# A change to a kernel

A Trainium2 kernel in raw Bass. Each change is traced through the code before it is run; then its result is given, and at the end why.

## The inputs

From the reference program:

~~~python
kernel_name = 'mk_adaln_d2_jaxref_r8_3e0628'
~~~

The reference program's inputs, by name, type and shape:

~~~text
L0_attn_x: float32 [8, 512, 128]
L0_attn_w: float32 [128]
L0_attn_u: float32 [128]
L0_attn_time_mix_k: float32 [1, 1, 128]
L0_attn_time_mix_v: float32 [1, 1, 128]
L0_attn_time_mix_r: float32 [1, 1, 128]
L0_attn_Wk: float32 [128, 128]
L0_attn_Wv: float32 [128, 128]
L0_attn_Wr: float32 [128, 128]
L0_attn_Wo: float32 [128, 128]
L0_ffn_weight: float32 [128, 128]
L0_ffn_bias: float32 [128]
L0_c: float32 [8, 128]
L0_wmod: float32 [128, 768]
L1_attn_w_cq: float32 [128, 96]
L1_attn_g_qnorm: float32 [96]
L1_attn_w_dq_nope: float32 [96, 512]
L1_attn_w_dq_rope: float32 [96, 1024]
L1_attn_w_ckv: float32 [128, 32]
L1_attn_g_kvnorm: float32 [32]
L1_attn_w_dk_nope: float32 [32, 512]
L1_attn_w_dv: float32 [32, 512]
L1_attn_w_krope: float32 [128, 64]
L1_attn_w_imp: float32 [128, 1]
L1_attn_w_selk: float32 [128, 1536]
L1_attn_w_selv: float32 [128, 512]
L1_attn_w_wink: float32 [128, 1536]
L1_attn_w_winv: float32 [128, 512]
L1_attn_w_gate: float32 [128, 3]
L1_attn_w_proj: float32 [512, 128]
L1_ffn_wf: float32 [128, 128]
L1_ffn_uf: float32 [128, 128]
L1_ffn_bf: float32 [128]
L1_ffn_wi: float32 [128, 128]
L1_ffn_ui: float32 [128, 128]
L1_ffn_bi: float32 [128]
L1_ffn_wc: float32 [128, 128]
L1_ffn_uc: float32 [128, 128]
L1_ffn_bc: float32 [128]
L1_ffn_wo: float32 [128, 128]
L1_ffn_uo: float32 [128, 128]
L1_ffn_bo: float32 [128]
L1_ffn_in_c: float32 [128]
L1_c: float32 [8, 128]
L1_wmod: float32 [128, 768]
~~~

## The kernel

This version passes the check below. Parts that the changes do not touch are left out, as marked.

~~~python
from contextlib import ExitStack
import concourse.bass as bass
import numpy as np
from concourse import mybir
ALU = mybir.AluOpType
ACT = mybir.ActivationFunctionType
F32 = mybir.dt.float32
BF16 = mybir.dt.bfloat16
FP16 = mybir.dt.float16
FP8 = mybir.dt.float8e4
AX_X = mybir.AxisListType.X
ds = bass.ds
P = 128
B, T = 8, 512
NT = T // P
# ... lines 16 to 28 left out
WIDE = [("c", 2 * B), ("vecs", 11), ("gap", 31), ("ident", P), ("wkT", P), ("wvT", P), ("wrT", P), ("woT", P), ("ffn", P),
# ... lines 30 to 60 left out
def group_tasks(q, g, last=False, first=False):
# ... lines 62 to 97 left out
        before = [] if tasks is START else START if tasks is FIRST else START + FIRST
# ... lines 99 to 110 left out
        self.first, self.last = tasks is FIRST, tasks is LAST
# ... lines 112 to 120 left out
    def at(self, step, who=None):
# ... lines 122 to 147 left out
        self.eng, self.sem, self.base, self.n, self.total = eng, sem, 0, 0, 0
# ... lines 149 to 161 left out
    def settle(self, n=None):
        self.eng.wait_ge(self.sem, self.base + (self.n if n is None else n))
def build(nc, wide_d, mods_d, lat_d, x_d, out_d):
    with ExitStack() as ctx:
        def sb(name, shape, dt=F32):
            return ctx.enter_context(nc.sbuf_tensor(name, shape, dt))
        def sem(name):
            return ctx.enter_context(nc.semaphore(name))
        bank = [ctx.enter_context(nc.psum_tensor(f"bank{n}", [P, 512], F32)) for n in range(8)]
# ... lines 171 to 177 left out
        X = sb("X", [P, B * T])
# ... lines 179 to 245 left out
        rw = cv(T)
        wog = cv(P)
# ... lines 248 to 250 left out
        x1 = cv(2, NT, P)
# ... lines 252 to 294 left out
        st6, mv, rstd = few(NT, 6), few(NT, 2), few(NT)
        st6a, mva = few(NT, 6), few(NT, 2)
        st6b, mvb = few(NT, 6), few(NT, 2)
# ... lines 298 to 304 left out
        nm2 = few(16)
        l2 = few(16)
        gmx = few(HALF_B)
        gsm = few(HALF_B)
        m8 = few(8)
        nwn = cst[:, 0:1]
        wn = cst[:, 1:2]
        hbf = cst[:, 2:3]
        hbi = cst[:, 3:4]
        mhalf = cst[:, 4:12]
        mone = cst[:, 12:16]
        s_mods = sem("mods_loaded")
        s_wide = sem("weights_loaded")
        s_late = sem("attention_weights_loaded")
        s_x = sem("x_loaded")
        s_dve = sem("dve_steps")
        s_pool = sem("pool_steps")
        s_set = sem("pool_setup_done")
        s_lws = sem("latent_weights_scaled")
        s_scr = sem("scores_copied")
        s_x0 = sem("first_x_loaded")
        s_gt = sem("output_gates_in_psum")
        s_gproj = sem("output_gates_ready")
        s_tc = sem("silu_tanh")
        s_silu = sem("silu_ready")
        s_modc = sem("modc_in_psum")
        s_rows = sem("modrow_in_psum")
        s_rowsa = sem("modrow_read_by_act")
        s_ew = sem("exp_w")
        s_setup = sem("dve_setup_done")
        s_var = sem("variance_ready")
        s_rstd = sem("rstd_ready")
        s_var1 = sem("input_moments_ready")
        s_var2 = sem("ffn_moments_ready")
        s_var3 = sem("output_moments_ready")
        s_dev1 = sem("input_deviation_ready")
        s_dev2 = sem("ffn_deviation_ready")
        s_dev3 = sem("output_deviation_ready")
        s_z = sem("z_ready")
        s_zT = sem("zT_in_psum")
        s_h = sem("h_ready")
        s_k = sem("k_in_psum")
        s_v = sem("v_in_psum")
# ... lines 348 to 353 stand in the diff
        s_tr = sem("tanh_r_ready")
        s_rw = sem("rwkv_ready")
        s_wog = sem("gated_wo_ready")
        s_wdg = sem("gated_wd_ready")
        s_y = sem("attn0_in_psum")
        s_n2 = sem("ffn_normed")
        s_h2m = sem("ffn_norm_modulated")
        s_codes = sem("ffn_codes_ready")
        s_xd = sem("xd_ready")
        s_xdT = sem("xdT_in_psum")
        s_xdTr = sem("xdT_read")
        s_ffn = sem("ffn0_in_psum")
        s_z3 = sem("z3_ready")
        s_z3T = sem("z3T_in_psum")
        s_h3 = sem("h3_ready")
        s_sc = sem("scores_in_psum")
        s_rank = sem("rank_ready")
        s_rankT = sem("rankT_in_psum")
        s_ge = sem("gate_exps")
        s_gs = sem("gate_shifted")
        s_hTc = sem("hTc_ready")
        s_zc = sem("zc_ready")
        s_projg = sem("gated_proj_ready")
        s_rr = sem("rms_ready")
        s_nq = sem("normed_latents_ready")
        s_kr = sem("shared_key_rotated")
        s_rope = sem("rotated_ready")
        s_ksd = sem("selected_keys_ready")
        s_krA = sem("shared_key_moved_even")
        s_krB = sem("shared_key_moved_odd")
        s_ksm = sem("selected_keys_moved")
        s_lq = sem("rotated_queries_moved")
        s_lx = sem("rotated_keys_moved")
        s_ln = sem("q_and_latent_parts_moved")
        s_lk = sem("window_parts_moved")
        s_qk = sem("scores_ready")
        s_seen = sem("scores_seen")
        s_max = sem("row_max_ready")
        s_p = sem("probs_ready")
        s_pT = sem("probsT_in_psum")
        s_pa = sem("probsT_moved_by_act")
        s_pd = sem("probsT_moved_by_dve")
        s_pv = sem("half_pv_done")
# ... lines 397 to 430 left out
        def _(sp):
            c_at = WIDE_AT["ident"][0] + P
# ... lines 433 to 437 left out
            for b in range(B):
                sp.dma_start(X[:, b * T:(b + 1) * T].rearrange("p (j c) -> p j c", c=P), xv[:, b]).then_inc(s_x if b else s_x0, 16)
# ... lines 440 to 514 left out
        def _(pool):
# ... lines 516 to 528 left out
            def deviation(b, n, seen, moments, used, made):
                pool.wait_ge(seen, b + 1)
                step(pool.tensor_tensor(vpe, moments[:, :, 1], epsc[:, 0], ALU.add))
                step(pool.tensor_tensor(nmean, moments[:, :, 0], mone, ALU.mult))
# ... lines 533 to 539 left out
            def gate_wo(b):
                if b > 0:
                    pool.wait_ge(s_y, b)
                pool.tensor_tensor(wog, w("woT"), modrow[:, b % 2, 0], ALU.mult).then_inc(s_wog, 1)
            def gate_ffn(b):
                if b > 0:
                    pool.wait_ge(s_ffn, b)
# ... lines 547 to 555 left out
            def modulate_ffn(b):
# ... lines 557 to 561 left out
                pool.tensor_tensor(h2, h2, modrow[:, b % 2:b % 2 + 1, 1].to_broadcast([P, NT, P]), ALU.add).then_inc(s_h2m, 1)
            def rope(turn, kind, k):
# ... lines 564 to 579 left out
                pool.tensor_tensor(stX2, rt[0], rt[1], ALU.add).then_inc(s_rope, 1)
                pool.wait_ge(s_rope, use + 1)
            def shared_key(turn, moved):
# ... lines 583 to 588 left out
                pool.tensor_tensor(stX1[0:ROPE], rt[2][0:ROPE], rt[3][0:ROPE], ALU.add).then_inc(s_kr, 1)
                pool.wait_ge(s_kr, turn.nb + 1)
            def rms(turn):
                pool.wait_ge(s_ga, turn.read("cqkv"))
                step(pool.tensor_tensor(rr, ss, epsc[:, 1:3], ALU.add))
# ... lines 594 to 610 left out
            def norm_out(b):
                pool.wait_ge(s_var, b + 1)
                step(pool.tensor_tensor(vpe, mv[:, :, 1], epsc[:, 0], ALU.add))
# ... lines 614 to 618 left out
            for b in range(-2, B + 2):
# ... lines 620 to 623 left out
                if 0 <= b < B:
                    deviation(b, 1, s_var2, mvb, s_n2, s_dev2)
# ... lines 626 to 629 left out
                if 0 <= b - 1 < B:
                    deviation(b - 1, 2, s_var3, mv, s_z3, s_dev3)
                if 0 <= b < B:
                    modulate_ffn(b)
                if 0 <= b + 1 < B:
                    pool.wait_ge(s_rowsa, b + 2)
# ... lines 636 to 696 left out
        def _(act):
            A = act.activation
            act.wait_ge(s_mods, 32)
            A(silt, w("c"), ACT.Tanh, scale=0.5).then_inc(s_tc, 1)
            act.wait_ge(s_wide, 16)
            A(nwn, vec("w"), ACT.Exp).then_inc(s_ew, 1)
            def row_read(b):
                act.wait_ge(s_rows, b + 1)
                if b > 1:
                    act.wait_ge(s_wdg, b - 1)
                A(modrow[:, b % 2].rearrange("p a c -> p (a c)"), bank[4][:], ACT.Copy).then_inc(s_rowsa, 1)
            def output_gates(n):
                act.wait_ge(s_gt, n + 1)
                A(garow1[:, n * HALF_B:(n + 1) * HALF_B].rearrange("p b c -> p (b c)"), bank[7][:], ACT.Copy).then_inc(s_gproj, 1)
            def normed(dst, src, n):
                for j in range(NT):
                    last = A(dst[:, j], src(j), ACT.Identity, scale=devs[:, n, j:j + 1], bias=moves[:, n, j:j + 1])
                return last
            def rows(b):
                return lambda j: X[:, b * T + j * P:b * T + (j + 1) * P]
            def normed_mix(b):
                act.wait_ge(s_dev1, b + 1)
                if b > 0:
                    act.wait_ge(s_zT, b)
                normed(z, rows(b), 0).then_inc(s_z, 1)
            def mix_input(b):
                act.wait_ge(s_zT, b + 1)
                if b > 0:
                    act.wait_ge(s_r, b)
                A(hA[:, 1:T + 1], bank[0][:], ACT.Identity, bias=modc[:, 0, b:b + 1], scale=modc[:, 1, b:b + 1]).then_inc(s_h, 1)
            def receptance(b):
                act.wait_ge(s_r, b + 1)
                if b > 0:
                    act.wait_ge(s_rw, b)
                A(tr, bank[3][:], ACT.Tanh, scale=0.5).then_inc(s_tr, 1)
            def exponentials(b):
                act.wait_ge(s_qd, b + 1)
                if b > 0:
                    act.wait_ge(s_den, b)
                A(ex[:, 0], qd, ACT.Relu, scale=-1.0, bias=nu[:])
                A(ex[:, 1], qd, ACT.Relu, scale=-1.0, bias=wn)
                A(ex[:, 2], qd, ACT.Relu, bias=vec("u"))
                A(ex[:, 3], qd, ACT.Relu, bias=nwn).then_inc(s_arg, 1)
# ... lines 740 to 746 stand in the diff
                normed(h2, lambda j: x1[:, b % 2, j], 1).then_inc(s_n2, 1)
            def ffn_input(b):
                act.wait_ge(s_xdT, b + 1)
                if b > 0:
# ... lines 751 to 756 stand in the diff
                normed(z3, rows(b), 2).then_inc(s_z3, 1)
            def attention_input(b):
                act.wait_ge(s_z3T, b + 1)
                A(HT[:, b * T:(b + 1) * T], bank[0][:], ACT.Identity, bias=modc[:, 6, b:b + 1],
                  scale=modc[:, 7, b:b + 1], accum_out=hsum[:, b:b + 1]).then_inc(s_h3, 1)
            def positive(sem_, value):
                if not (isinstance(value, int) and value <= 0):
                    act.wait_ge(sem_, value)
            def read(turn, name, k):
                act.wait_ge(s_g, turn.filled(name, k))
                G, p, g = bank[7], turn.p0 + k, turn.g(k)
                if name == "kr":
                    if not turn.tasks is START:
                        act.wait_ge(s_rope, (turn.p0 + 3) * 2)
                    A(rt[0][0:ROPE], G[0:ROPE], ACT.Copy)
                    last = A(rt[1][0:ROPE], G[ROPE:P], ACT.Copy)
                elif name[0] == "x":
                    positive(s_rope, p * 2 + (name[2] == "k"))
                    if name == "x1q" and g == 0:
                        act.wait_ge(s_kr, turn.nb + 1)
                    last = A(rt[int(name[1]) - 1], G[:], ACT.Copy)
                elif name in ("nq", "nk1"):
                    positive(s_ln, (p * 2 + (name == "nk1")) * (16 * HG))
                    last = A(stN, G[:], ACT.Copy)
                elif name == "nk3":
                    positive(s_lk, p * (16 * HG))
                    last = A(stM, G[:], ACT.Copy)
                elif name in ("vw", "vl"):
                    positive(s_pv, (p - 1) * (2 * GR))
                    last = A(V[int(name == "vw")][g % 2].rearrange("p t c -> p (t c)"), G[:], ACT.Copy)
                elif name == "sel":
                    last = A(sel4, G[:, 0:KEEP], ACT.Identity,
                             bias=modc[:, 6, ds(turn.nb, 1)], scale=modc[:, 7, ds(turn.nb, 1)])
                elif name == "cqkv":
                    if not turn.tasks is START:
                        act.wait_ge(s_c, turn.nb)
                    A(lat.rearrange("p j c -> p (j c)"), G[:], ACT.Copy)
                    for j in range(NT):
                        for a, (lo, hi) in enumerate(((0, QL), (QL, P))):
                            at = slice(j * P + lo, j * P + hi)
                            last = A(latT[:, at], G[:, at], ACT.Square, accum_out=ss[:, a, j:j + 1])
                elif name == "nqT":
                    last = A(latT, G[:], ACT.Copy)
                elif name == "z3T":
                    last = A(HT[:, (B - 1) * T:], G[:], ACT.Identity, bias=modc[:, 6, B - 1:B],
# ... lines 802 to 806 left out
                elif name == "vs":
                    for j in range(HG):
                        q = slice(j * KEEP, (j + 1) * KEEP)
                        last = A(vsbd[q, :, j], G[q, 0:NG * VH].rearrange("p (g v) -> p g v", g=NG), ACT.Copy)
                elif name == "z4T":
                    last = A(HT[:, ds(turn.b * T, T)], G[:], ACT.Identity, bias=modc[:, 9, ds(turn.b, 1)],
                             scale=modc[:, 10, ds(turn.b, 1)])
                else:
# ... lines 815 to 818 left out
                    last = A(gate, G[:], ACT.Tanh, bias=bias, scale=scale)
                last.then_inc(s_ga, 1)
            def attend(turn):
                n_units, u0 = len(turn.units), turn.u0
                for s in range(turn.n1):
# ... lines 824 to 828 left out
                    if turn.first and s in (2, 16):
# ... lines 830 to 832 left out
                        A(mine, mine, ACT.Exp, scale=1.0 / T).then_inc(s_ge, 1)
                    k = s - T_LAG
                    if turn.n0 <= k < n_units and MOVER[turn.units[k][3][0]] == "act":
                        act.wait_ge(s_pT, u0 + (k + 1))
                        positive(s_pv, turn.half_free(k))
                        A(turned(turn, k), turned_bank(turn, k), ACT.Copy).then_inc(s_pa, 1)
                    if s < n_units:
                        q, h, a, tiles = turn.units[s]
                        act.wait_ge(s_max, u0 + (s + 1))
                        at_p = 0
                        for t, n, _ in laid(tiles):
                            c = turn.col(s, t)
                            here = Pb[:, s % 4, at_p:at_p + n]
                            done = A(here, here, ACT.Exp, bias=nmax[:, c:c + 1], scale=-1.0, accum_out=lsum[:, c:c + 1])
                            at_p += n
                        done.then_inc(s_p, 1)
                    r, late, known = turn.rows(s, MOVE)
                    if known and late == 0:
                        act.wait_ge(s_sp, turn.r0 + (r + 1))
                        positive(s_nrm, turn.r0 + r)
                        A(ivT, bank[6][:], ACT.Copy).then_inc(s_iv, 1)
                    if s < n_units and s % GU == 13:
                        act.wait_ge(s_s2m, turn.p0 + (s // GU + 1))
                        A(p2, p2, ACT.Exp).then_inc(s_p2, 1)
            start = Turn(START)
            def slot(b, where):
                name = SLOTS.get((b, where))
                if name and READER.get(name, "act") == "act":
                    read(start, name, 0)
            normed_mix(0)
            act.wait_ge(s_setup, 1)
            for b in range(-2, B + 1):
                if b == -1:
                    exponentials(0)
                    row_read(0)
                if 0 < b + 2 < B:
                    normed_mix(b + 2)
                if 0 <= b - 2 < B:
                    normed_attention(b - 2)
                if 0 <= b + 2 < B:
                    mix_input(b + 2)
                if 0 < b < B:
                    row_read(b)
                if 0 <= b < 2:
                    output_gates(b)
                slot(b - 1, "end")
                slot(b, "top")
                if 0 <= b - 2 < B:
                    attention_input(b - 2)
                if 0 < b + 1 < B:
                    exponentials(b + 1)
# ... lines 884 to 892 stand in the diff
            for i in range(B - 1):
                attend(Turn(FULL, i))
            turn = Turn(LAST, B - 1)
            attend(turn)
            for name in TAIL:
                if READER.get(name, "act") == "act":
                    read(turn, name, 0)
            for n, (gate, bias, scale) in enumerate(((gf, hbf, 0.5), (gi, hbi, 0.5), (gg, vec("bc"), 1.0))):
                act.wait_ge(s_tg, n + 1)
                A(gate, bank[n][:], ACT.Tanh, bias=bias, scale=scale).then_inc(s_tga, 1)
            for b in range(B):
                act.wait_ge(s_op, b + 1)
                if b >= 4:
                    act.wait_ge(s_hg, b - 3)
                A(ho[:, b % 4], bank[out_bank[b]][:], ACT.Tanh, bias=vec("bo")).then_inc(s_ho, 1)
        @block.vector
        def _(v):
            step = Steps(v, s_dve)
            TS, TT, STT, CP = v.tensor_scalar, v.tensor_tensor, v.scalar_tensor_tensor, v.tensor_copy
            def relay():
                step.settle()
                CP(cells[:, 1:2], cells[:, 0:1])
            def moments(src, part, out):
                for j in range(NT):
                    last = v.bn_stats(part[:, j], src(j))
                step(last)
                step.settle()
                for j in range(NT):
                    last = v.bn_aggr(out[:, j], part[:, j])
                return last
            def stats(src):
                for j in range(NT):
                    last = v.bn_stats(st6[:, j], src(j))
                step(last)
                relay()
                for j in range(NT):
                    last = v.bn_aggr(mv[:, j], st6[:, j])
                last.then_inc(s_var, 1)
            def quantise(b, src):
                nb = NT * P // MXB
                blocks = src.rearrange("p (n m) -> p n m", m=MXB)
                step(v.tensor_reduce(mxs_(nb), blocks, AX_X, ALU.max, apply_absolute_value=True))
                step.settle()
# ... lines 936 to 942 left out
                TT(codes, blocks, mxi_(nb, 1).to_broadcast([P, nb, MXB]), ALU.mult, saturate=False).then_inc(s_codes, 1)
            def quantise_weight():
# ... lines 945 to 961 left out
                step(TT(q8[:, 0:P], wT, xd[:, 3], ALU.mult, saturate=False))
                relay()
                step(TT(wdT, q8[:, 0:P], xd[:, 2], ALU.mult))
# ... lines 965 to 970 left out
            def gate_fix(x, ta, tb):
# ... lines 972 to 976 left out
                step(STT(x, ta, -1.0, tb, ALU.add, ALU.mult))
            def tile(b, j):
                return X[:, ds(b * T + j * P, P)]
            def norm_mix(b):
# ... lines 981 to 986 left out
                moments(lambda j: tile(b, j), st6a, mva).then_inc(s_var1, 1)
            v.wait_ge(s_tc, 1)
            step(STT(silt, silt, 1.0, w("c"), ALU.add, ALU.mult))
# ... lines 990 to 995 left out
            for n, (name, share) in enumerate((("wkT", "tmk"), ("wvT", "tmv"), ("wrT", "tmr"))):
# ... lines 997 to 1000 left out
                step(TT(wpast[:, n], wpast[:, n], w(name), ALU.subtract))
# ... lines 1002 to 1009 left out
            for n in (1, 4, 7, 10):
                step(TS(modc[:, n], modc[:, n], 1.0, None, ALU.add))
# ... lines 1012 to 1014 left out
            step(TS(brow, modc[:, 5], vec("b0"), None, ALU.mult))
            step.settle()
            CP(cells[:, 1:2], cells[:, 0:1]).then_inc(s_setup, 1)
            def latent_weights():
                v.wait_ge(s_late, 32)
                step(TS(LW[0:QL, 0:DQ_N], LW[0:QL, 0:DQ_N], LW[0:QL, DQ_N:LAT_N], (QL / QD) ** 0.5, ALU.mult, ALU.mult))
                step(TS(LW[QL:P, 0:KV_N], LW[QL:P, 0:KV_N], LW[QL:P, DQ_N:LAT_N], float(KVL) ** 0.5, ALU.mult, ALU.mult))
                step(TS(w("kr"), w("kr"), 1.0 / HEADS, None, ALU.mult))
                step(TS(w("krsw", 0, HALF), w("krsw", 0, HALF), -1.0 / HEADS, None, ALU.mult))
                step(TS(w("krsw", HALF, HALF), w("krsw", HALF, HALF), 1.0 / HEADS, None, ALU.mult))
                step.settle()
                CP(cells[:, 1:2], cells[:, 0:1]).then_inc(s_lws, 1)
            def maxima(b):
                v.wait_ge(s_k, b + 1)
                step(v.tensor_tensor_scan(pp[:, 1:T + 1], wn.to_broadcast([P, T]), bank[1][:], -1e38, ALU.add, ALU.max))
                step.settle()
                if b > 0:
                    v.wait_ge(s_exp, b)
                TT(qd, bank[1][:], pp[:, 0:T], ALU.subtract).then_inc(s_qd, 1)
            def summed(b):
                v.wait_ge(s_exp, b + 1)
                v.wait_ge(s_v, b + 1)
                step(TT(ev, ex[:, 1], bank[2][:], ALU.mult))
                TT(num, ex[:, 0], bank[2][:], ALU.mult).then_inc(s_vr, 1)
                step(v.tensor_tensor_scan(bb[:, 1:T + 1], ex[:, 3], ex[:, 1], 0.0, ALU.mult, ALU.add))
                step.settle()
                step(v.tensor_tensor_scan(aa[:, 1:T + 1], ex[:, 3], ev, 0.0, ALU.mult, ALU.add))
                step(TT(den, ex[:, 2], bb[:, 0:T], ALU.mult))
                step.settle()
                step(TT(num2, ex[:, 2], aa[:, 0:T], ALU.mult))
                step.settle()
                v.wait_ge(s_vr, b + 1)
                step(TT(num, num, num2, ALU.add))
                TT(den, den, ex[:, 0], ALU.add).then_inc(s_den, 1)
            def inverse(b):
                v.wait_ge(s_den, b + 1)
                step(v.reciprocal(den, den))
            def weighted(b):
                step.settle()
                step(TT(num, num, den, ALU.mult))
                step.settle()
                v.wait_ge(s_tr, b + 1)
                if b > 0:
# ... lines 1058 to 1075 stand in the diff
                step(CP(stat1[:, b * NT:(b + 1) * NT, 0], mv[:, :, 0]))
                step(CP(stat1[:, b * NT:(b + 1) * NT, 1], devs[:, 2]))
            def norm_latents(b):
                v.wait_ge(s_rr, b + 1)
                rb = rr.rearrange("p a (j o) -> p a j o", o=1)
                TT(lat[:, :, 0:QL], lat[:, :, 0:QL], rb[:, 0].to_broadcast([P, NT, QL]), ALU.mult)
                TT(lat[:, :, QL:P], lat[:, :, QL:P], rb[:, 1].to_broadcast([P, NT, KVL]), ALU.mult).then_inc(s_nq, 1)
            def scores_copied():
                v.wait_ge(s_sc, HALF_B)
                step(CP(top, bank[5][:]))
                CP(marked, bank[5][:]).then_inc(s_scr, 1)
            def top_found():
                step.settle()
                step(v.max(m8, marked))
            def top_marked():
                step.settle()
                step(v.match_replace(marked, m8, marked, -3e38))
            def top_flagged():
                step.settle()
                step(TT(marked, top, marked, ALU.not_equal))
            def top_counted():
                step.settle()
                step(v.tensor_tensor_scan(top, one[:].to_broadcast([P, T]), marked, 0.0, ALU.mult, ALU.add))
            def top_ranked():
                step.settle()
                TT(top, top, marked, ALU.mult).then_inc(s_rank, 1)
            def tokens(b, j):
                return TS(zc[:, j], X[:, ds(b * T + j * P, P)], stat1[:, ds(b * NT + j, 1), 0],
                          stat1[:, ds(b * NT + j, 1), 1], ALU.subtract, ALU.mult)
            def pick(b, j):
                return TS(onehot[:, j], w("iota"), rankT[:, j, ds(b, 1)], None, ALU.is_equal)
            def read(turn, name, k):
                v.wait_ge(s_g, turn.filled(name, k))
                G = bank[7]
                if name == "o2":
                    v.wait_ge(s_nrm, (turn.p0 + k) * GR + 1)
                    TT(ocT, ocT, G[:], ALU.add).then_inc(s_gd, 1)
                    v.wait_ge(s_gd, turn.read("o2", k))
                elif name == "s2":
                    v.transpose(p2, G[:]).then_inc(s_gd, 1)
                elif name == "score":
                    step(CP(top, G[:]))
                    CP(marked, G[:]).then_inc(s_gd, 1)
                    v.wait_ge(s_gd, turn.read("score"))
                elif name == "gates":
# ... lines 1121 to 1125 left out
                    TT(mine, mine, gmx.rearrange("p (b o) -> p b o", o=1).to_broadcast([P, HALF_B, 3]), ALU.subtract).then_inc(s_gs, 1)
# ... lines 1127 to 1131 left out
                elif name == "op":
                    TT(X[:, ds(turn.b * T, T)], X[:, ds(turn.b * T, T)], G[:], ALU.add).then_inc(s_gd, 1)
                else:
# ... lines 1135 to 1137 left out
                    step(TT(ksp[:, 1], kp[:, 1], cosk, ALU.mult))
                    step(TT(kst, kp[:, 2], sink, ALU.mult))
                    step.settle()
                    step(TT(ksp[:, 1], ksp[:, 1], kst, ALU.subtract))
                    step.settle()
                    step(TT(ksp[:, 2], kp[:, 1], sink, ALU.mult))
                    step(TT(kst, kp[:, 2], cosk, ALU.mult))
                    CP(ksp[:, 0], kp[:, 0]).then_inc(s_gd, 1)
                    step.settle()
                    TT(ksp[:, 2], ksp[:, 2], kst, ALU.add).then_inc(s_ksd, 1)
            def normed_out(b):
                v.wait_ge(s_rstd, b + 1)
                v.wait_ge(s_ksm, (b + 1 if isinstance(b, int) else b + 2) * (16 * 3 * HG))
                for j in range(NT):
                    made = TS(z4[:, j], X[:, ds(b * T + j * P, P)], mv[:, j, 0:1], rstd[:, j:j + 1], ALU.subtract, ALU.mult)
                made.then_inc(s_z4, 1)
            def cell_forget(seen, count):
                v.wait_ge(seen, count)
                step(STT(gf, gf, 1.0, c_st, ALU.add, ALU.mult))
            def cell_input():
                return step(STT(gi, gi, 1.0, gg, ALU.add, ALU.mult))
            def cell_sum(before):
                step.settle(before)
                return step(TT(gf, gf, gi, ALU.add))
# ... lines 1162 to 1164 left out
            def attend(turn):
# ... lines 1166 to 1170 left out
                def selected_shifted(q):
# ... lines 1172 to 1174 left out
                    TT(p2v, p2v, nm2.rearrange("p (n o) -> p n o", o=1).to_broadcast([P, 16, KEEP]), ALU.add).then_inc(s_s2m, 1)
                def selected_sums(q):
                    v.wait_ge(s_p2, p0 + (q + 1))
                    mark["l2"] = step(v.tensor_reduce(l2, p2v, AX_X, ALU.add))
# ... lines 1179 to 1202 left out
                def row_normed(r):
# ... lines 1204 to 1208 left out
                    TT(wcT if a else ocT, bank[5][:], ivT, ALU.mult).then_inc(s_nrm, 1)
                def row_added(r):
                    q, a = divmod(r, GR)
                    if a == 1:
                        v.wait_ge(s_nrm, r0 + (r + 1))
                        TT(ocT, ocT, wcT, ALU.add).then_inc(s_comb, 1)
                        v.wait_ge(s_comb, p0 + (q + 1))
                for s in range(turn.n1):
# ... lines 1217 to 1219 left out
                    if s < n_units:
# ... lines 1221 to 1226 left out
                        for t, n, at in laid(tiles):
                            c = turn.col(s, t)
                            last = v.tensor_tensor_reduce(Pb[:, s % 4, at_p:at_p + n],
                                                          bank[turn.score_bank(s)][:, at:at + n],
                                                          w("mask", T - n), -1.0, 3e38, ALU.add, ALU.min, nmax[:, c:c + 1])
# ... lines 1232 to 1285 left out
                    if g == 0 and not turn.first:
                        if at == 0:
                            step(CP(gtc[:, 1], gates[:, ds(turn.nb, 1)].rearrange("p b n -> p (b n)")))
                        if at == 9:
                            v.wait_ge(s_gd, turn.read("op", q - 1))
                            CP(cells[:, 1:2], cells[:, 0:1])
                            stats(lambda j: X[:, ds(turn.b * T + j * P, P)])
# ... lines 1293 to 1303 left out
            for b in range(-2, B + 1):
                if b == 7:
                    read(start, "rank", 0)
                    for j in range(NT):
                        last = pick(0, j)
                    last.then_inc(s_zc, 1)
                if 0 <= b < B:
                    summed(b)
                if 0 <= b + 1 < B:
                    maxima(b + 1)
                if 0 <= b < B:
                    inverse(b)
                if 0 <= b - 1 < B:
                    quantised_ffn(b - 1)
                if 0 <= b < B:
                    weighted(b)
                if b == 7:
                    read(start, "ks", 0)
                if b == 4:
                    norm_latents(0)
                if b == 6:
                    scores_copied()
                    v.wait_ge(s_scr, 1)
                    for n in range(KEEP // 8):
                        top_found()
                        top_marked()
                    top_flagged()
                    top_counted()
                    top_ranked()
                    for j in range(NT):
                        tokens(0, j)
                if b == 0:
                    latent_weights()
                if b == -1:
                    norm_mix(1)
                if 1 < b + 3 < B:
                    norm_mix(b + 3)
                if 0 <= b < B:
                    norm_ffn(b)
                if 0 <= b - 2 < B:
                    keep_moments(b - 2)
                if b == -2:
                    quantise_weight()
                if 0 <= b - 1 < B:
# ... lines 1348 to 1353 stand in the diff
                mine = gates[:, half * HALF_B:(half + 1) * HALF_B]
                v.wait_ge(s_ge, half + 1)
                step(v.tensor_reduce(gsm, mine, AX_X, ALU.add))
                step.settle()
                step(v.reciprocal(gsm, gsm))
                step.settle()
                step(TT(mine, mine, gsm.rearrange("p (b o) -> p b o", o=1).to_broadcast([P, HALF_B, 3]), ALU.mult))
                if half == 0:
                    step.settle()
                    step(CP(gtc[:, 1], gates[:, 0]))
            attend(Turn(FIRST))
            TS(c_st, vec("in_c").to_broadcast([P, T]), 1.0, None, ALU.mult).then_inc(s_c, 1)
            step.settle()
            step.end_part()
            for i in range(B - 1):
                step.loop(i, STEPS_C)
                step(CP(gtc[:, 0], gates[:, ds(i, 1)].rearrange("p b n -> p (b n)")))
                attend(Turn(FULL, i))
            step.end_loop(B - 1)
            step(CP(gtc[:, 0], gates[:, B - 1]))
            turn = Turn(LAST, B - 1)
            attend(turn)
            read(turn, "op", NG - 2)
            v.wait_ge(s_gd, turn.read("op", NG - 2))
            CP(cells[:, 1:2], cells[:, 0:1])
            stats(lambda j: X[:, ds((B - 1) * T + j * P, P)])
            normed_out(B - 1)
            cell_forget(s_tga, 1)
            v.wait_ge(s_tga, 3)
            cell_new(cell_sum(cell_input()))
            v.wait_ge(s_c, B + 1)
            def out_gated(b):
                v.wait_ge(s_ho, b + 1)
                if b >= 4:
                    v.wait_ge(s_oT, b - 3)
                TS(hg[:, b % 4], ho[:, b % 4], modc[:, 11, b:b + 1], None, ALU.mult).then_inc(s_hg, 1)
            def out_added(b):
                v.wait_ge(s_oT, b + 1)
                TT(ob[:, b].rearrange("p j c -> p (j c)"), X[:, b * T:(b + 1) * T], bank[out_bank[b]][:], ALU.add).then_inc(s_ob, 1)
            for b in range(B + 2):
                if b < B:
                    out_gated(b)
                if b >= 2:
                    out_added(b - 2)
        @block.tensor
        def _(pe):
            MM = pe.matmul
            ident = w("ident")
            pe.wait_ge(s_silu, 1)
            for l in range(2):
                for n in range(6):
                    last = MM(bank[0][:, (6 * l + n) * B:(6 * l + n + 1) * B], wmod[:, l, n * P:(n + 1) * P],
                              silu[:, l * B:(l + 1) * B], start=True, stop=True)
            last.then_inc(s_modc, 1)
            pe.wait_ge(s_setup, 1)
            def spread_rows(dst, columns):
                for n, column in enumerate(columns):
                    last = MM(dst[:, n * P:(n + 1) * P], column.to_broadcast([P, P]), ident, start=True, stop=True)
# ... lines 1412 to 1418 stand in the diff
                    pe.wait_ge(s_gproj, n)
                spread_rows(bank[7], [modc[:, 8, b:b + 1] for b in range(n * HALF_B, (n + 1) * HALF_B)]).then_inc(s_gt, 1)
            def turn(dst, src):
                for j in range(NT):
                    last = pe.transpose(dst[:, j * P:(j + 1) * P], src[:, j], ident)
                return last
            def turn_input(b):
                pe.wait_ge(s_z, b + 1)
                if b > 0:
                    pe.wait_ge(s_h, b)
                if b > 3:
                    pe.wait_ge(s_xdTr, b - 3)
                turn(bank[0], z).then_inc(s_zT, 1)
            def project_key(b):
                pe.wait_ge(s_h, b + 1)
                if b > 0:
                    pe.wait_ge(s_qd, b)
                MM(bank[1][:], w("wkT"), hA[:, 1:T + 1], start=True, stop=False)
                MM(bank[1][:], wpast[:, 0], hA[:, 0:T], start=False, stop=True).then_inc(s_k, 1)
            def project_value(b):
                if b > 0:
                    pe.wait_ge(s_vr, b)
                MM(bank[2][:], w("wvT"), hA[:, 1:T + 1], start=True, stop=False)
                MM(bank[2][:], wpast[:, 1], hA[:, 0:T], start=False, stop=True).then_inc(s_v, 1)
            def project_receptance(b):
                if b > 0:
                    pe.wait_ge(s_tr, b)
# ... lines 1446 to 1455 stand in the diff
                if b > 0:
                    pe.wait_ge(s_h3, b)
                else:
# ... lines 1459 to 1467 stand in the diff
                    last = MM(bank[6][:, j * P:(j + 1) * P], xdT[:, j * P:(j + 1) * P], wdg, start=False, stop=(j == NT - 1))
                last.then_inc(s_ffn, 1)
            def turn_attention(b):
                pe.wait_ge(s_z3, b + 1)
                pe.wait_ge(s_h, min(b + 5, B))
                pe.wait_ge(s_xdTr, b + 1)
                turn(bank[0], z3).then_inc(s_z3T, 1)
            def score(dst, b):
                pe.wait_ge(s_h3, b + 1)
                at = b % HALF_B * NOPE
                return MM(dst[at:at + NOPE], w("imp").to_broadcast([P, NOPE]), HT[:, b * T:(b + 1) * T], start=True, stop=True)
            def project(dst, name, g):
                if name == "nk1":
                    return MM(dst[:], LW[QL:P, g * P:(g + 1) * P], latT[QL:P], start=True, stop=True)
                part = {"n": 0, "1": 1, "2": 2}[name[0] if name[0] == "n" else name[1]]
                col = (part * NG + g) * P
                if name.endswith("q"):
                    return MM(dst[:], LW[0:QL, col:col + P], latT[0:QL], start=True, stop=True)
                return MM(dst[:], w("wink", col, P), hTc, start=True, stop=True)
            def fill(turn, name, k):
                n = turn.index[name, k]
                if n > 0:
                    _, before, kb = turn.tasks[n - 1]
                    pe.wait_ge(s_gd if READER.get(before) else s_ga, turn.read(before, kb))
                elif turn.tasks is not START:
                    pe.wait_ge(s_ga, turn.act0)
                    pe.wait_ge(s_gd, turn.dve0)
                G, g, p = bank[7], turn.g(k), turn.p0 + k
                if name == "kr":
                    MM(G[0:ROPE], w("kr"), hTc, start=True, stop=True)
                    last = MM(G[ROPE:P], w("krsw"), hTc, start=True, stop=True)
                elif name == "rank":
                    pe.wait_ge(s_rank, 2 if turn.first else 1)
                    for j in range(NT):
                        last = pe.transpose(G[:, j * P:(j + 1) * P], top[:, j * P:(j + 1) * P], ident)
                elif name == "z3T":
                    pe.wait_ge(s_z3, B)
                    last = turn4(G, z3)
                elif name == "score":
                    for b in range(HALF_B, B):
                        last = score(G, b)
                elif name == "gates":
                    half = turn.first * HALF_B
                    pe.wait_ge(s_h3, half + HALF_B)
                    for n in range(3):
                        last = MM(G[:, n * HALF_B:(n + 1) * HALF_B], w("gate", n, 1).to_broadcast([P, P]), hsum[:, half:half + HALF_B],
                                  start=True, stop=True)
                elif name == "sel":
                    pe.wait_ge(s_zc, turn.nb + 1)
                    for j in range(NT):
                        last = MM(G[:, 0:KEEP], zc[:, j], onehot[:, j], start=(j == 0), stop=(j == NT - 1))
                elif name == "ks":
                    for c in range(3 * NG):
                        last = MM(G[:, c * KEEP:(c + 1) * KEEP], w("selk", c * P, P), sel4, start=True, stop=True)
                elif name == "cqkv":
                    pe.wait_ge(s_hTc, turn.nb + 1)
                    for j in range(NT):
                        last = MM(G[:, j * P:(j + 1) * P], hTc[:, j * P:(j + 1) * P], w("cqkv"), start=True, stop=True)
# ... lines 1526 to 1528 left out
                elif name == "vs":
                    for j in range(HG):
                        mine = w("selv").rearrange("p (g j v) -> p g j v", g=NG, j=HG)[:, :, j]
                        last = MM(G[j * KEEP:(j + 1) * KEEP, 0:NG * VH].rearrange("p (g v) -> p g v", g=NG), sel4, mine,
                                  start=True, stop=True)
                elif name == "vw":
                    for t in range(NT):
                        last = MM(G[:, t * P:(t + 1) * P], hTc[:, t * P:(t + 1) * P], w("winv", g * P, P),
                                  start=True, stop=True)
                elif name == "vl":
                    for t in range(NT):
                        last = MM(G[:, t * P:(t + 1) * P], latT[QL:P, t * P:(t + 1) * P],
                                  LW[QL:P, HEADS * VH + g * P:HEADS * VH + (g + 1) * P], start=True, stop=True)
                elif name == "s2":
                    if g == 0:
                        pe.wait_ge(s_ksm, turn.nb * (16 * 3 * HG) + 16 * 3 * HG)
                    for j in range(HG):
                        last = MM(G[j * KEEP:(j + 1) * KEEP], KS[0:QD, g, j], Qb[g % 2][0:QD, j], start=True, stop=True)
                elif name == "o2":
                    pe.wait_ge(s_p2t, p + 1)
                    last = MM(G[:], vsbd[:, g].rearrange("p j v -> p (j v)"), p2T, start=True, stop=True)
                elif name == "op":
# ... lines 1551 to 1553 left out
                    for t in range(NT):
                        last = MM(G[:, t * P:(t + 1) * P], ocT[:, (NT - 1 - t) * P:(NT - t) * P], projg[:, g],
# ... lines 1556 to 1559 left out
                elif name in ("gf", "gi", "gc"):
                    pe.wait_ge(s_c, turn.b + 1)
                    MM(G[:], w(f"w{name[1]}T"), HT[:, ds(turn.b * T, T)], start=True, stop=False)
                    last = MM(G[:], w(f"u{name[1]}T"), c_st, start=False, stop=True)
# ... lines 1564 to 1567 left out
            def attend(turn):
                n_units, u0, p0 = len(turn.units), turn.u0, turn.p0
                def values(r, low):
# ... lines 1571 to 1583 left out
                    for c in range(top + 1):
                        n = P if c == top else 2 * P
                        for h in range(HG):
                            rows = slice(h * VH, (h + 1) * VH)
                            last = MM(bank[5][rows, low * 2 * P:low * 2 * P + n], V[a][turn.g(q) % 2][:, c, rows],
                                      PT[low][:, h, c * 2 * P:c * 2 * P + n], start=(c == 0), stop=(c == top))
                    last.then_inc(s_pv, 1)
                def spread(r):
# ... lines 1592 to 1595 left out
                    for n in range(NT):
                        last = pe.transpose(bank[6][:, n * P:(n + 1) * P], ivX[:, n * P:(n + 1) * P], ident)
                    last.then_inc(s_sp, 1)
                for s in range(turn.n1):
                    if s < n_units:
# ... lines 1601 to 1617 left out
                        for t, n, at in laid(tiles):
                            last = MM(B_[:, at:at + n], query(t), Kb[a][g % 2][0:QD, h, 0:n], start=True, stop=True)
# ... lines 1620 to 1628 left out
                    if turn.n0 <= k < n_units:
# ... lines 1630 to 1638 left out
                        for n, c in enumerate(order):
                            last = pe.transpose(bank[3 + k % 2][:, n * P:(n + 1) * P], Pb[:, k % 4, c * P:(c + 1) * P], ident)
# ... lines 1641 to 1683 left out
            def gate_past(n, name):
                MM(bank[n][:], w(f"u{name}T"), c_st, start=True, stop=False)
            def gate_now(n, name):
                MM(bank[n][:], w(f"w{name}T"), HT[:, (B - 1) * T:], start=False, stop=True).then_inc(s_tg, 1)
            def out_first(b):
                MM(bank[out_bank[b]][:], w("wo2T"), HT[:, b * T:(b + 1) * T], start=True, stop=False)
            def out_cell(b):
                MM(bank[out_bank[b]][:], w("uoT"), c_st, start=False, stop=True).then_inc(s_op, 1)
            def out_turned(b):
                pe.wait_ge(s_hg, b + 1)
                for j in range(NT):
                    last = pe.transpose(bank[out_bank[b]][:, j * P:(j + 1) * P], hg[:, b % 4, j * P:(j + 1) * P], ident)
# ... lines 1696 to 1772 left out
~~~

## The check

Each version is built for the chip and then run in the instruction-level simulator with its race detector on. The run must end, and the outputs must be finite and agree with the reference within bounds. A version can fail by a data race, a semaphore race, a deadlock, NaN or inf, wrong values, a read of memory that it has not written, or a refusal by the build. The simulator fills memory that was never written with NaN and refuses most reads of bytes that still belong to an earlier tile. The race detector takes semaphore waits and drains, with what follows from them, as order. Queue order serves between TensorE's matmuls and transposes, except in the row-tile case below; on another engine it does not order a compute instruction's write after an earlier compute instruction's read, whatever the distance. It also counts as data races, when nothing orders them, two engines on one PSUM bank and 32-partition quadrant, reads included; two matmuls from different row tiles of one tiling mode into one bank and quadrant; and two Pool instructions in which different Q7 cores both read or both write the same 16 partitions, the cores being counted from each operand's start partition. A wait on an engine's compute instruction covers its earlier compute instructions. Most reads of SBUF or PSUM bytes last written under another tensor's name are refused, padding included.

## Change 1, to the kernel above

~~~diff
--- before.py
+++ after.py
@@ -348,6 +348,8 @@
         s_r = sem("r_in_psum")
         s_qd = sem("key_gap_ready")
         s_den = sem("denominator_summed")
+        s_x1 = sem("x1_kept")
+        s_x2 = sem("x2_kept")
         s_arg = sem("exponents_ready")
         s_exp = sem("exps_ready")
         s_vr = sem("v_read")
@@ -740,7 +742,16 @@
                 act.wait_ge(s_arg, b + 1)
                 A(ex[:, 0:2], ex[:, 0:2], ACT.Exp, scale=-1.0)
                 A(ex[:, 2:4], ex[:, 2:4], ACT.Exp, scale=-1.0).then_inc(s_exp, 1)
+            def keep_ffn(b):
+                act.wait_ge(s_y, b + 1)
+                if b > 1:
+                    act.wait_ge(s_ffn, b - 1)
+                A(x1[:, b % 2].rearrange("p a c -> p (a c)"), bank[4][:], ACT.Copy).then_inc(s_x1, 1)
+            def keep_attention(b):
+                act.wait_ge(s_ffn, b + 1)
+                A(X[:, b * T:(b + 1) * T], bank[6][:], ACT.Copy).then_inc(s_x2, 1)
             def normed_ffn(b):
+                act.wait_ge(s_x1, b + 1)
                 act.wait_ge(s_dev2, b + 1)
                 if b > 0:
                     act.wait_ge(s_codes, b)
@@ -751,6 +762,7 @@
                     act.wait_ge(s_ffn, b)
                 A(xdT, bank[0][:], ACT.Copy).then_inc(s_xdTr, 1)
             def normed_attention(b):
+                act.wait_ge(s_x2, b + 1)
                 act.wait_ge(s_dev3, b + 1)
                 if b > 0:
                     act.wait_ge(s_z3T, b)
@@ -884,9 +896,13 @@
                 if 0 <= b + 1 < B:
                     receptance(b + 1)
                 slot(b, "mid")
+                if 0 <= b < B:
+                    keep_ffn(b)
                 if 0 <= b - 1 < B:
                     ffn_input(b - 1)
                 slot(b, "out")
+                if 0 <= b - 1 < B:
+                    keep_attention(b - 1)
                 if 0 <= b < B:
                     normed_ffn(b)
             attend(Turn(FIRST))
@@ -1058,18 +1074,13 @@
                     v.wait_ge(s_y, b)
                 STT(rw, tr, 1.0, num, ALU.add, ALU.mult).then_inc(s_rw, 1)
             def norm_ffn(b):
-                v.wait_ge(s_y, b + 1)
-                kept = x1[:, b % 2]
-                step(TT(kept.rearrange("p a c -> p (a c)"), X[:, b * T:(b + 1) * T], bank[4][:], ALU.add))
-                step.settle()
-                moments(lambda j: kept[:, j], st6b, mvb).then_inc(s_var2, 1)
+                v.wait_ge(s_x1, b + 1)
+                moments(lambda j: x1[:, b % 2, j], st6b, mvb).then_inc(s_var2, 1)
             def quantised_ffn(b):
                 v.wait_ge(s_h2m, b + 1)
                 quantise(b, h2.rearrange("p a c -> p (a c)"))
             def norm_attention(b):
-                v.wait_ge(s_ffn, b + 1)
-                step(TT(X[:, b * T:(b + 1) * T], x1[:, b % 2].rearrange("p a c -> p (a c)"), bank[6][:], ALU.add))
-                step.settle()
+                v.wait_ge(s_x2, b + 1)
                 moments(lambda j: tile(b, j), st6, mv).then_inc(s_var3, 1)
             def keep_moments(b):
                 v.wait_ge(s_z3, b + 1)
@@ -1348,6 +1359,7 @@
                     norm_attention(b - 1)
             read(start, "gates", 0)
             step.settle()
+            v.wait_ge(s_x2, B)
             v.wait_ge(s_h3, B - 1)
             v.wait_ge(s_pool, STEPS_POOL_A)
             def gates_normed(half):
@@ -1412,7 +1424,7 @@
                 return last
             def rows(b):
                 if b > 0:
-                    pe.wait_ge(s_var2, b)
+                    pe.wait_ge(s_x1, b)
                 spread_rows(bank[4], [modc[:, n, b:b + 1] for n in range(2, 6)]).then_inc(s_rows, 1)
             def output_gates(n):
                 if n > 0:
@@ -1446,10 +1458,12 @@
                 MM(bank[3][:], w("wrT"), hA[:, 1:T + 1], start=True, stop=False)
                 MM(bank[3][:], wpast[:, 2], hA[:, 0:T], start=False, stop=True).then_inc(s_r, 1)
             def project_out(b):
+                pe.wait_ge(s_rowsa, b + 1)
+                MM(bank[4][:], ident, X[:, b * T:(b + 1) * T], start=True, stop=False)
                 pe.wait_ge(s_rw, b + 1)
                 pe.wait_ge(s_wog, b + 1)
                 for j in range(NT):
-                    last = MM(bank[4][:, j * P:(j + 1) * P], rw[:, j * P:(j + 1) * P], wog, start=True, stop=True)
+                    last = MM(bank[4][:, j * P:(j + 1) * P], rw[:, j * P:(j + 1) * P], wog, start=False, stop=(j == NT - 1))
                 last.then_inc(s_y, 1)
             def ffn(b):
                 pe.wait_ge(s_xd, b + 1)
@@ -1459,9 +1473,11 @@
                     pe.wait_ge(s_h, 4)
                 turn(bank[0], xd).then_inc(s_xdT, 1)
                 if b > 0:
-                    pe.wait_ge(s_var3, b)
+                    pe.wait_ge(s_x2, b)
                 MM(bank[6][:].rearrange("p (j c) -> p j c", c=P), brow[:, b:b + 1].to_broadcast([P, P]),
                    ident.rearrange("p (o c) -> p o c", o=1).to_broadcast([P, NT, P]), start=True, stop=False)
+                pe.wait_ge(s_x1, b + 1)
+                MM(bank[6][:], ident, x1[:, b % 2].rearrange("p a c -> p (a c)"), start=False, stop=False)
                 pe.wait_ge(s_xdTr, b + 1)
                 pe.wait_ge(s_wdg, b + 1)
                 for j in range(NT):
~~~

### Trace

1. The diff, hunk by hunk.
 - Semaphores: adds `s_x1` and `s_x2`.
 - ACT helpers: `keep_ffn` copies bank 4 to `x1[b % 2]`, and `keep_attention` copies bank 6 to `X`. `normed_ffn` and `normed_attention` gain waits.
 - ACT loop: places the two helpers.
 - DVE: `norm_ffn` and `norm_attention` lose their PSUM adds, each with a step and a settle, and wait on the new semaphores.
 - DVE tail: adds `v.wait_ge(s_x2, B)`.
 - PE `rows`: `s_var2` becomes `s_x1`.
 - PE `project_out`: an identity matmul of `X` opens bank 4, and the four products accumulate.
 - PE `ffn`: `s_var3` becomes `s_x2`; an identity matmul of `x1` joins bank 6.

2. Arithmetic and flags in bank 4. `MM(bank[4][:], ident, X[...], start=True, stop=False)` computes ident.T @ X, which is X, over 128 x 512 fp32, exactly one 2 KiB bank. It clears the bits of the whole bank and sets them on all 512 columns. The four products, 128 columns each, carry `start=False`, so each adds to its quarter. By the Trainium skill's PSUM page, a matmul without the first flag adds where the bit is set. Result: X + rw.T·wog, the old sum. No other bank 4 write is printed between opener and products.

3. Bank 6. The `brow` matmul starts the bank over 4 x 128 columns, the identity matmul adds `x1` over 512, and the four `xdT` products add. `keep_attention` then copies brow + x1 + products, which is what the removed DVE add formed. The operands are fp32 SBUF on 128 partitions, legal for TensorE, and ACT reading PSUM and writing fp32 SBUF is legal. Only summation order changes; a quantised code could move at a rounding edge, a small risk to the bounds.

4. Who wrote `X` before PE reads it? PE has no `s_x` wait in `project_out`. `turn_input(b)` waits `s_z, b + 1`; z comes from ACT reading `X` after `s_dev1`, which follows Pool's `s_var1` wait, which follows DVE's `norm_mix(b)`. The key and receptance that feed `rw` require `turn_input(b)`, but the identity matmul stands before the `s_rw` wait. The new `pe.wait_ge(s_rowsa, b + 1)` helps independently: for b >= 1 ACT runs `normed_mix(b + 1)`, and earlier `normed_mix(b)`, before `row_read(b)`; `row_read(0)` follows `normed_mix(0)`. The load is therefore ordered by that wait.

5. Bank 4 turnover. `row_read(b)` reads it, and PE waits `s_rowsa, b + 1` before the opener. `keep_ffn(b)` waits `s_y, b + 1`. `rows(b + 1)` waits `s_x1, b + 1`, after that read. For b = 0, 4, 7 the counts are (1,1,1), (5,5,5), (8,8, no next row). DVE has left the bank. No conflict in these uses.

6. Bank 6 turnover. `ffn(b)` waits `s_x2, b` before `brow`, so `keep_attention(b-1)` has finished. Last trip: `ffn(7)` waits 7, and `keep_attention(7)` in ACT trip b = 8 makes 8. `z3T` waits `s_z3, B`, which the `s_x2` wait in `normed_attention(7)` precedes.

7. `x1` slots. `keep_ffn(2)` overwrites slot 0 and waits `s_ffn, 1`, so PE's read in `ffn(0)` is over. DVE's read precedes `s_var2`, then Pool's `s_dev2`, then `normed_ffn(0)`. ACT's own read in `normed_ffn(0)` precedes `s_n2`, the modulation, codes, `xd` and so `s_ffn`. All old readers are covered. The new PE read waits `s_x1, b + 1`. At b = 7 slot 1 waits `s_ffn, 6`, which is `ffn(5)`: correct.

8. `X` overwrite. `keep_attention(b)` waits `s_ffn, b + 1`. The PE identity read came earlier in PE order, and the DVE and ACT reads of `norm_mix` fed `s_z`, upstream of it. Later readers: `norm_attention` waits `s_x2, b + 1`, as does `normed_attention`; `tokens` comes later on DVE. The tail `s_x2, B` also holds DVE behind the last copy.

9. What did the removed settles cover? `bn_stats` in `norm_ffn(b)` overwrites `st6b`, read by the previous `bn_aggr`. In trip b, `summed(b)` has settles on steps issued after that `bn_aggr`, and a wait covers earlier instructions. For `st6` at b = 8 there is no `summed`, but `quantised_ffn(7)` settles. `mv` is read by the two `keep_moments` steps just before; the settle inside `moments` stands before `bn_aggr`. `mvb`'s Pool reader is behind `s_dev2`, which ACT waited on before the next `s_x1`. Each closes.

10. Step counts: DVE's first part has sixteen fewer steps. `settle` uses `self.n`, and the loop constant `STEPS_C` concerns the attention loop, untouched. Pool's `STEPS_POOL_A` counts Pool steps only. No printed constant counts the removed ones.

11. Can ACT block? In trip b ACT now runs `receptance(b+1)`, `keep_ffn(b)`, `ffn_input(b-1)`, `keep_attention(b-1)`, `normed_ffn(b)`. `keep_ffn(b)` needs `project_out(b)`. That needs `rw(b)` from DVE `weighted(b)`, behind `quantised_ffn(b-1)`, behind `normed_ffn(b-1)` of the previous ACT trip. `tr(b)` was made a trip earlier, and `s_rowsa` earlier in the trip. For b = 0 there is no ffn term; for b = 4 the same order holds; at b = 8 only `ffn_input(7)` and `keep_attention(7)` remain.

12. What if PE issues `ffn(b-1)` before `project_out(b)`? Then its `s_xdTr, b` wait would need `ffn_input(b-1)`, now behind `keep_ffn(b)`, behind `project_out(b)`: a cycle. PE's main loop is left out. DVE's order gives a hint only: `norm_ffn(b)` waited for attention's output before `norm_attention(b-1)` waited for `ffn(b-1)`. That agrees with output first but does not prove it. The question stays open, and no printed line shows a cycle.

13. Similar for `rows(b)`: it now needs ACT's `keep_ffn(b-1)`, which follows `receptance(b)`. Were `rows(b)` issued before `project_receptance(b)`, it would hang; again the PE loop is unseen.

14. `keep_attention(b-1)` now precedes `normed_ffn(b)`. It needs `s_ffn, b`, whose inputs include `xdT`, read just before, and `wdg(b-1)`. Pool's `deviation(b-1, 2)` stands before `modulate_ffn(b)`, so Pool too asks for the residual before the normed rows of b. `normed_ffn(b)` needs `s_dev2, b + 1`, from `deviation(b, 1)`, earlier still. No printed cycle.

15. Weighing: every new buffer hand-over closes. The riskiest new access is the PE read of `x1` and its reuse, closed by `act.wait_ge(s_ffn, b - 1)` and `pe.wait_ge(s_x1, b + 1)`. Deadlock through the unseen PE order ranks first among the remaining risks, then rounding. The forecast is a pass.

Verdict before the run: it passes the check (chance of passing: 72 in 100).

### Result

The version passed the check. It also gave the right result on a Trainium2 chip.

## Why change 1 passed

A near version failed with a data race:

~~~text
PsumBankConflict: PSUM bank conflict (core 0): DVE READ(bank4) and the earlier Activation READ(bank4) both use PSUM bank 4, partitions 0-31, and nothing orders them: the earlier instruction is Activation instruction #34 and engine DVE is only synchronized with Activation instructions through #25.
Prior Instruction I-2796 : ACT Activation wait:S[attn0_in_psum]>=1 out=[dt.float32@arena_set+26976:[[32832, 128], [1, 512]]] in=[dt.float32@bank4_set:[[512, 128], [1, 512]], 0, 1, 0] func=ActivationFunctionType.Copy  update:S[x1_kept]++1
[cut]
~~~

From that version to this one:

~~~diff
--- before.py
+++ after.py
@@ -1075,12 +1075,12 @@
                 STT(rw, tr, 1.0, num, ALU.add, ALU.mult).then_inc(s_rw, 1)
             def norm_ffn(b):
-                v.wait_ge(s_y, b + 1)
-                moments(lambda j: bank[4][:, j * P:(j + 1) * P], st6b, mvb).then_inc(s_var2, 1)
+                v.wait_ge(s_x1, b + 1)
+                moments(lambda j: x1[:, b % 2, j], st6b, mvb).then_inc(s_var2, 1)
             def quantised_ffn(b):
                 v.wait_ge(s_h2m, b + 1)
                 quantise(b, h2.rearrange("p a c -> p (a c)"))
             def norm_attention(b):
-                v.wait_ge(s_ffn, b + 1)
-                moments(lambda j: bank[6][:, j * P:(j + 1) * P], st6, mv).then_inc(s_var3, 1)
+                v.wait_ge(s_x2, b + 1)
+                moments(lambda j: tile(b, j), st6, mv).then_inc(s_var3, 1)
             def keep_moments(b):
                 v.wait_ge(s_z3, b + 1)
@@ -1425,5 +1425,4 @@
             def rows(b):
                 if b > 0:
-                    pe.wait_ge(s_var2, b)
                     pe.wait_ge(s_x1, b)
                 spread_rows(bank[4], [modc[:, n, b:b + 1] for n in range(2, 6)]).then_inc(s_rows, 1)
@@ -1475,5 +1474,4 @@
                 turn(bank[0], xd).then_inc(s_xdT, 1)
                 if b > 0:
-                    pe.wait_ge(s_var3, b)
                     pe.wait_ge(s_x2, b)
                 MM(bank[6][:].rearrange("p (j c) -> p j c", c=P), brow[:, b:b + 1].to_broadcast([P, P]),
~~~

The easiest place to break is bank 4 once the sum is finished. `s_y` tells ACT that the sum is ready, and the normalisation on DVE needs the same values. Here only ACT reads the bank: `keep_ffn` waits `act.wait_ge(s_y, b + 1)`, copies to `x1[b % 2]` and raises `s_x1`. DVE's `v.wait_ge(s_x1, b + 1)` then admits `moments(lambda j: x1[:, b % 2, j], st6b, mvb)`, an SBUF read. PE refills the bank only after `pe.wait_ge(s_x1, b)`, which follows the one reader.

The near version let DVE wait on `s_y` and read `bank[4]` itself. Both engines started from the same event, with nothing between them. The message names the ACT copy waiting `S[attn0_in_psum]>=1` and updating `S[x1_kept]`; the DVE side is cut, likely `bn_stats` of `norm_ffn`.

The deciding rule is in the message and on the Trainium skill's PSUM page: two engines on one bank and quadrant collide, reads against reads included. Bank 6 had the same pattern with `s_ffn`; the message reports only bank 4. Whether the near version harms a chip was not run; the page describes an error and wrong read data.

The trace in hindsight. The forecast was right. Step 5 decided it with "DVE has left the bank" and the ordering through `s_x1`; step 6 does the same for bank 6.

Step 4 is false in "for b >= 1 ACT runs `normed_mix(b + 1)`": at b = 7 `normed_mix(8)` does not exist; `normed_mix(7)` ran in trip 5. Step 11 is false in "`s_rowsa` earlier in the trip" for b = 0: `row_read(0)` runs in trip -1. Step 9 is false in "`mv` is read by the two `keep_moments` steps": only the first reads `mv`; the second reads `devs[:, 2]`. None of the three alters its step's conclusion.

Step 6 rests on a call of `normed_attention(7)` that is not printed. Steps 12 and 13 left PE's order open, as its loop is left out; the passing run settles both: no hang. It also settles the rounding doubt of step 3.

To carry over. When a finished PSUM bank gains a copy to SBUF on one engine, check that every other engine's use of it, reads included, is moved to the copy or ordered with the copier by a semaphore.
